# A change to a kernel

A Trainium2 kernel in Tile. Each change is traced through the code before it is run; then its result is given, and at the end why.

## The inputs

The reference program's inputs, by name, type and shape:

~~~text
L0_attn_x: float32 [8, 512, 128]
L0_attn_w_qkv: float32 [384, 128]
L0_attn_w_out: float32 [128, 128]
L0_ffn_ln1_g: float32 [128]
L0_ffn_ln1_b: float32 [128]
L0_ffn_ln2_g: float32 [128]
L0_ffn_ln2_b: float32 [128]
L0_ffn_w_qkv: float32 [128, 384]
L0_ffn_w_o: float32 [128, 128]
L0_ffn_w_gate: float32 [128, 8]
L0_ffn_w1: float32 [8, 128, 512]
L0_ffn_b1: float32 [8, 512]
L0_ffn_w2: float32 [8, 512, 128]
L0_ffn_b2: float32 [8, 128]
~~~

## The kernel

This version passes the check below. Lines that stand in the diff are not repeated here, as marked.

~~~python
from collections import deque
from contextlib import ExitStack
import concourse.bass as bass
import concourse.tile as tile
from concourse import mybir
from concourse.masks import make_identity
from concourse._compat import with_exitstack
F32 = mybir.dt.float32
BF16 = mybir.dt.bfloat16
AF = mybir.ActivationFunctionType
ALU = mybir.AluOpType
AX = mybir.AxisListType
PSUM = bass.MemoryType.PSUM
P = 128
# ... lines 15 to 28 stand in the diff
    tc: tile.TileContext,
    x: bass.AP,
    a_w_qkv: bass.AP,
    a_w_out: bass.AP,
    ln1_g: bass.AP,
    ln1_b: bass.AP,
    ln2_g: bass.AP,
    ln2_b: bass.AP,
    f_w_qkv: bass.AP,
    f_w_o: bass.AP,
    w_gate: bass.AP,
    w1: bass.AP,
    b1: bass.AP,
    w2: bass.AP,
    b2: bass.AP,
    out: bass.AP,
):
    nc = tc.nc
    cp = ctx.enter_context(tc.tile_pool(name="const", bufs=1))
    keep = ctx.enter_context(tc.tile_pool(name="keep", bufs=1))
# ... lines 49 to 81 stand in the diff
    for e in range(E):
        nc.gpsimd.memset(rev[:, :, e], float(E - e))
    NV = E * NF + 4
    rows = cp.tile([NV, P], F32, name="rows")
    nc.scalar.dma_start(rows[0 : E * NF, :], b1.rearrange("e (c p) -> (e c) p", p=P))
    for i, v in enumerate((ln1_g, ln1_b, ln2_g, ln2_b)):
        nc.scalar.dma_start(rows[E * NF + i : E * NF + i + 1, :], v.rearrange("(o p) -> o p", o=1))
    pr = small("prow")
    nc.tensor.transpose(pr[:, 0:NV], rows, ident[0:NV, 0:NV])
    cols = cp.tile([P, NV], F32, name="cols")
    nc.vector.tensor_copy(cols, pr[:, 0:NV])
    b1_sb = cols[:, 0 : E * NF].rearrange("p (e c) -> p e c", c=NF)
    lnp = cols[:, E * NF : NV]
    wg_sb = cp.tile([P, E], F32, name="wg_sb")
# ... lines 96 to 135 stand in the diff
            nc.vector.bn_aggr(mv[:, t, :], st[:, t, :])
        nc.gpsimd.tensor_scalar(rstd, mv[:, :, 1], EPS, None, ALU.add)
        nc.gpsimd.tensor_tensor(rstd, rstd, nhalf, ALU.pow)
        for t in range(NT):
            eng.tensor_scalar(
# ... lines 141 to 200 stand in the diff
                    py[:, t * P : (t + 1) * P], oT[:, t * P : (t + 1) * P], wo[L],
                    start=True, stop=True,
                )
# ... lines 204 to 234 stand in the diff
            for t in range(NT):
                nc.tensor.matmul(
                    pl[:, t * E : (t + 1) * E], xfT[:, b, t * P : (t + 1) * P], wg_sb,
                    start=True, stop=True,
                )
            lg, pr, mx, sm = g("lg"), g("pr"), g("gmx", 1), g("gsm", 1)
            nc.vector.tensor_copy(lg.rearrange("p t e -> p (t e)"), pl[:, 0 : NT * E])
# ... lines 242 to 248 stand in the diff
            cur, tops, hits = pr, [], []
            for k in range(2):
                m, hit, key = g(f"m{k}", 1), g(f"hit{k}"), g(f"key{k}", 1)
                nc.vector.tensor_reduce(out=m, in_=cur, axis=AX.X, op=ALU.max)
                nc.vector.tensor_tensor(hit, cur, bc(m), ALU.is_equal)
                nc.vector.tensor_tensor(hit, hit, rev, ALU.mult)
                nc.vector.tensor_reduce(out=key, in_=hit, axis=AX.X, op=ALU.max)
                nc.vector.tensor_tensor(hit, hit, bc(key), ALU.is_equal)
                tops.append(m)
                hits.append(hit)
                if k == 0:
                    cur = g("rest")
                    nc.vector.scalar_tensor_tensor(cur, hit, -2.0, pr, ALU.mult, ALU.add)
            nc.vector.tensor_tensor(tops[0], tops[0], tops[1], ALU.add)
            nc.vector.reciprocal(tops[0], tops[0])
# ... lines 264 to 518 stand in the diff
            nc.sync.dma_start(gT, gates_d[b])
            gb = mp.tile([P, E * S], F32, tag="gb", name=f"gb{b}")
            nc.sync.dma_start(
                gb, gates_d[b].rearrange("e s -> (e s)").partition_broadcast(P)
            )
            return gT, gb
        def hidden(b, e):
            hT = mp.tile([P, NF, S], F32, tag="hT", name=f"hT{b}_{e}", bufs=3)
            for c2 in range(NF // 2):
                t = big(f"h{b}_{e}_{c2}")
                for j in range(2):
                    c = 2 * c2 + j
                    nc.tensor.matmul(
                        t[:, j, :], w1_sb[:, e, c * P : (c + 1) * P], xfT[:, b, :],
                        start=True, stop=True,
                    )
                for j in range(2):
                    c = 2 * c2 + j
                    nc.scalar.activation(
                        hT[:, c, :], t[:, j, :], AF.Gelu_apprx_tanh, bias=b1_sb[:, e, c : c + 1], scale=1.0
                    )
            return hT
        gates = {0: load_gates(0)}
        hTs = {(0, 0): hidden(0, 0)}
        acc = None
        for b in range(B):
            if b + 1 < B:
                gates[b + 1] = load_gates(b + 1)
            gT, gb = gates.pop(b)
            acc = mp.tile([P, S], F32, tag="acc", name=f"acc{b}")
            pb = small(f"pb{b}")
            nc.tensor.matmul(pb, b2_sb, gT, start=True, stop=True)
            nc.scalar.copy(acc, pb)
            for e in range(E):
                nxt = (b, e + 1) if e + 1 < E else (b + 1, 0)
                if nxt[0] < B:
                    hTs[nxt] = hidden(*nxt)
                hT = hTs.pop((b, e))
                py = small(f"pe{b}_{e}")
                for c in range(NF):
                    nc.tensor.matmul(
                        py, w2_sb[:, e, c, :], hT[:, c, :], start=(c == 0), stop=(c == NF - 1)
                    )
                tmp = mp.tile([P, S], F32, tag="tmp", name=f"tmp{b}_{e}")
                nc.vector.tensor_tensor(tmp, py, gb[:, e * S : (e + 1) * S], ALU.mult)
                nc.gpsimd.tensor_tensor(acc, acc, tmp, ALU.add)
            pt = small(f"pf{b}")
            for t in range(NT):
                nc.tensor.transpose(pt[:, t * P : (t + 1) * P], acc[:, t * P : (t + 1) * P], ident)
            r = mp.tile([P, NT, D], F32, tag="rf", name=f"rf{b}")
            nc.vector.tensor_tensor(
                r.rearrange("p t d -> p (t d)"), pt, xsum[:, b].rearrange("p t d -> p (t d)"), ALU.add
            )
            y = mp.tile([P, NT, D], F32, tag="y", name=f"y{b}")
            layer_norm(mp, r, y, f"f{b}", nc.vector)
            nc.sync.dma_start(out[b].rearrange("(t p) d -> p t d", p=P), y)
_INS = [
    'L0_attn_x', 'L0_attn_w_qkv', 'L0_attn_w_out', 'L0_ffn_ln1_g', 'L0_ffn_ln1_b',
    'L0_ffn_ln2_g', 'L0_ffn_ln2_b', 'L0_ffn_w_qkv', 'L0_ffn_w_o', 'L0_ffn_w_gate',
    'L0_ffn_w1', 'L0_ffn_b1', 'L0_ffn_w2', 'L0_ffn_b2',
]
_OUTS = [((8, 512, 128), 'float32')]
def kernel(**inputs):
    import numpy as _np
    import concourse.bacc as _bacc
    import concourse.tile as _tile
    from concourse import mybir as _mybir
    from concourse.bass_utils import run_bass_kernel_spmd as _run
    nc = _bacc.Bacc("TRN2", target_bir_lowering=False, num_devices=1)
    arrays, args = {}, []
    for name in _INS:
        a = _np.ascontiguousarray(inputs[name])
        arrays[f"in_{name}_dram"] = a
        args.append(nc.dram_tensor(f"in_{name}_dram", a.shape, _mybir.dt.from_np(a.dtype), kind="ExternalInput").ap())
    for i, (shape, dtype) in enumerate(_OUTS):
        dt = _mybir.dt.from_np(_np.dtype(dtype))
        args.append(nc.dram_tensor(f"out_{i}_dram", shape, dt, kind="ExternalOutput").ap())
    with _tile.TileContext(nc) as tc:
        attn_moe_kernel(tc, *args)
    r = _run(nc, [arrays], core_ids=[0])
    got = tuple(r.results[0][f"out_{i}_dram"] for i in range(len(_OUTS)))
    return got[0]
~~~

## The check

Each version is built for the chip and then run in the instruction-level simulator with its race detector on. The run must end, and the outputs must be finite and agree with the reference within bounds. A version can fail by a data race, a semaphore race, a deadlock, NaN or inf, wrong values, a read of memory that it has not written, or a refusal by the build. The simulator fills memory that was never written with NaN and refuses most reads of bytes that still belong to an earlier tile. Tile gives a tile its slot at its first write; tiles of one tag take their slots in the order in which the code first writes them, while other ready work may be reordered; a deadlock over slots is found when the kernel is built.

## Change 1, to the kernel above

~~~diff
--- before.py
+++ after.py
@@ -15,14 +15,14 @@
 B, S, D = 8, 512, 128
 NT = S // P
 H, HD = 16, 8
-HG = 4
-NG = H // HG
+R = 4
 HP = 32
 E, F = 8, 512
 NF = F // P
 EPS = 1e-5
 NEG = -1e30
 SCALE = HD ** -0.5
+LAG = 16
 @with_exitstack
 def attn_moe_kernel(
     ctx: ExitStack,
@@ -49,33 +49,49 @@
     ps = ctx.enter_context(tc.tile_pool(name="ps", bufs=2, space=PSUM))
     dram = ctx.enter_context(tc.tile_pool(name="dram", bufs=1, space=bass.MemoryType.DRAM))
     def big(name):
-        return ps.tile([P, 2, 512], F32, tag="big", name=name, bufs=3)
+        return ps.tile([P, 2, 512], F32, tag="big", name=name, bufs=2)
     def small(name):
-        return ps.tile([P, 512], F32, tag="small", name=name, bufs=2)
+        return ps.tile([P, 512], F32, tag="small", name=name, bufs=4)
     ident = cp.tile([P, P], F32, name="ident")
     make_identity(nc, ident)
-    ident_b = cp.tile([P, P], BF16, name="ident_b")
-    nc.vector.tensor_copy(ident_b, ident)
-    mask_f = cp.tile([P, 2, 2, P], F32, name="mask_f")
-    nc.gpsimd.memset(mask_f, 0.0)
-    nc.gpsimd.affine_select(
-        out=mask_f[:, :, 0, :], in_=mask_f[:, :, 0, :], compare_op=ALU.is_ge, fill=NEG,
-        base=0, pattern=[[0, 2], [1, P]], channel_multiplier=-1,
+    masks = cp.tile([P, 2, 4, P], BF16, name="masks")
+    eye = cp.tile([P, 2, HP], BF16, name="eye")
+    with tc.tile_pool(name="mload", bufs=1) as ml:
+        mask_f = ml.tile([P, 2, 4, P], F32, name="mask_f")
+        eye_f = ml.tile([P, 2, HP], F32, name="eye_f")
+        nc.gpsimd.memset(mask_f, 0.0)
+        nc.gpsimd.memset(eye_f, 0.0)
+        for r in range(R):
+            g = slice(HP * r, HP * (r + 1))
+            nc.gpsimd.affine_select(
+                out=mask_f[g, 0], in_=mask_f[g, 0], compare_op=ALU.is_ge, fill=NEG,
+                base=0, pattern=[[-HP, 4], [1, P]], channel_multiplier=-1,
+            )
+            nc.gpsimd.affine_select(
+                out=mask_f[g, 1], in_=mask_f[g, 1], compare_op=ALU.is_ge, fill=NEG,
+                base=0, pattern=[[HP, 4], [-1, P]], channel_multiplier=1,
+            )
+            nc.gpsimd.affine_select(
+                out=eye_f[g], in_=eye_f[g], compare_op=ALU.not_equal, fill=1.0,
+                base=0, pattern=[[0, 2], [-1, HP]], channel_multiplier=1,
+            )
+        nc.vector.tensor_copy(
+            masks.rearrange("p a c m -> p (a c m)"), mask_f.rearrange("p a c m -> p (a c m)")
+        )
+        nc.vector.tensor_copy(eye.rearrange("p a i -> p (a i)"), eye_f.rearrange("p a i -> p (a i)"))
+    GT, LT = 0, 1
+    kmask = cp.tile([P, 4], F32, name="kmask")
+    nc.vector.tensor_reduce(
+        out=kmask, in_=ident.rearrange("p (r v d) -> p v r d", r=R, v=4), axis=AX.XY, op=ALU.add
     )
-    nc.gpsimd.affine_select(
-        out=mask_f[:, :, 1, :], in_=mask_f[:, :, 1, :], compare_op=ALU.is_ge, fill=NEG,
-        base=0, pattern=[[0, 2], [-1, P]], channel_multiplier=1,
+    augp = cp.tile([P, 4], F32, name="augp")
+    nc.vector.tensor_reduce(
+        out=augp, in_=ident.rearrange("p (r w d) -> p d w r", r=R, w=4)[:, 0], axis=AX.X, op=ALU.add
     )
-    mask = cp.tile([P, 4 * P], BF16, name="mask")
-    nc.vector.tensor_copy(mask, mask_f.rearrange("p a b k -> p (a b k)"))
-    aug4 = cp.tile([P, HG], F32, name="aug4")
-    nc.gpsimd.memset(aug4, 0.0)
-    nc.gpsimd.affine_select(
-        out=aug4, in_=aug4, compare_op=ALU.not_equal, fill=-1.0,
-        base=-HD, pattern=[[-HP, HG]], channel_multiplier=1,
-    )
-    aug = cp.tile([P, 1], F32, name="aug")
-    nc.vector.tensor_reduce(out=aug, in_=aug4, axis=AX.X, op=ALU.add)
+    aug = cp.tile([P, 4], F32, name="aug")
+    nc.vector.tensor_scalar(aug, augp, -1.0, None, ALU.mult)
+    def aug_of(v):
+        return (v + 2) % 4
     nhalf = cp.tile([P, NT], F32, name="nhalf")
     nc.gpsimd.memset(nhalf, -0.5)
     rev = cp.tile([P, NT, E], F32, name="rev")
@@ -96,40 +112,28 @@
     nc.scalar.dma_start(wg_sb, w_gate)
     b2_sb = cp.tile([E, D], F32, name="b2_sb")
     nc.scalar.dma_start(b2_sb, b2)
-    wq, wk, wv, wo = [], [], [], []
-    for L in range(2):
-        for lst, nm in ((wq, "wq"), (wk, "wk")):
-            t = cp.tile([P, H, HP], F32, name=f"{nm}{L}")
-            nc.gpsimd.memset(t, 0.0)
-            lst.append(t)
-        wv.append(cp.tile([P, D], F32, name=f"wv{L}"))
-        wo.append(cp.tile([P, D], F32, name=f"wo{L}"))
+    w_in = [cp.tile([P, 3, D], F32, name=f"w_in{L}") for L in range(2)]
+    wo = [cp.tile([P, D], F32, name=f"wo{L}") for L in range(2)]
     with tc.tile_pool(name="wload", bufs=1) as wl:
         w0 = wl.tile([P, 4, D], F32, name="w0")
         nc.sync.dma_start(w0[:, 0:3, :], a_w_qkv.rearrange("(c p) d -> p c d", p=P))
         nc.sync.dma_start(w0[:, 3, :], a_w_out)
-        w3 = wl.tile([P, 3, D], F32, name="w3")
-        nc.scalar.dma_start(w3, f_w_qkv.rearrange("d (c o) -> d c o", c=3))
+        nc.scalar.dma_start(w_in[1], f_w_qkv.rearrange("d (c o) -> d c o", c=3))
         nc.scalar.dma_start(wo[1], f_w_o)
         pw = small("pw")
         for c in range(4):
             nc.tensor.transpose(pw[:, c * P : (c + 1) * P], w0[:, c, :], ident)
-        nc.vector.tensor_copy(wq[0][:, :, 0:HD], pw[:, 0:P].rearrange("p (h d) -> p h d", h=H))
-        nc.vector.tensor_copy(wk[0][:, :, 0:HD], pw[:, P : 2 * P].rearrange("p (h d) -> p h d", h=H))
-        nc.scalar.copy(wv[0], pw[:, 2 * P : 3 * P])
+        nc.vector.tensor_copy(w_in[0].rearrange("p c o -> p (c o)"), pw[:, 0 : 3 * P])
         nc.scalar.copy(wo[0], pw[:, 3 * P : 4 * P])
-        nc.vector.tensor_copy(wq[1][:, :, 0:HD], w3[:, 0, :].rearrange("p (h d) -> p h d", h=H))
-        nc.vector.tensor_copy(wk[1][:, :, 0:HD], w3[:, 1, :].rearrange("p (h d) -> p h d", h=H))
-        nc.vector.tensor_copy(wv[1], w3[:, 2, :])
+    xsum = keep.tile([P, B, NT, D], F32, name="xsum")
+    xfT = keep.tile([P, B, S], F32, name="xfT")
     w1_sb = keep.tile([P, E, F], F32, name="w1_sb")
     w2_sb = keep.tile([P, E, NF, D], F32, name="w2_sb")
-    xsum = keep.tile([P, B, NT, D], F32, name="xsum")
-    xfT = keep.tile([P, B, S], F32, name="xfT")
     gates_d = dram.tile([B, E, S], F32, name="gates_d")
     def layer_norm(pool, src, dst, name, eng):
-        st = pool.tile([P, NT, 6], F32, tag="st", name=f"st_{name}")
-        mv = pool.tile([P, NT, 2], F32, tag="mv", name=f"mv_{name}")
-        rstd = pool.tile([P, NT], F32, tag="rstd", name=f"rstd_{name}")
+        st = pool.tile([P, NT, 6], F32, tag="st", name=f"st_{name}", bufs=2)
+        mv = pool.tile([P, NT, 2], F32, tag="mv", name=f"mv_{name}", bufs=2)
+        rstd = pool.tile([P, NT], F32, tag="rstd", name=f"rstd_{name}", bufs=2)
         for t in range(NT):
             nc.vector.bn_stats(st[:, t, :], src[:, t, :])
         for t in range(NT):
@@ -141,60 +145,74 @@
                 dst[:, t, :], src[:, t, :], mv[:, t, 0:1], rstd[:, t : t + 1],
                 ALU.subtract, ALU.mult,
             )
-    with tc.tile_pool(name="att", bufs=2) as ap:
+    with tc.tile_pool(name="att", bufs=2) as ap, tc.manual_schedule(
+        engines={mybir.EngineType.PE}
+    ):
         vbuf = []
         for i in range(2):
-            t = ap.tile([P, NT, H, HP], F32, name=f"vbuf{i}", bufs=1)
+            t = ap.tile([P, NT, R, 4, HP], F32, name=f"vbuf{i}", bufs=1)
             nc.gpsimd.memset(t, 0.0)
-            nc.gpsimd.memset(t[:, :, :, HD : HD + 1], 1.0)
+            for v in range(4):
+                c = 16 + v % 2
+                nc.gpsimd.memset(t[:, :, :, v, c : c + 1], 1.0)
             vbuf.append(t)
-        mxbuf = []
-        for i in range(3):
-            t = ap.tile([P, NT, P], F32, name=f"mxbuf{i}", bufs=1)
-            nc.gpsimd.memset(t, 0.0)
-            mxbuf.append(t)
-        xin, x1, actT, osb = {}, {}, {}, {}
+        mxbuf = {}
+        for vp in range(2):
+            for i in range(2):
+                t = ap.tile([P, NT, P], F32, name=f"mxbuf{vp}_{i}", bufs=1)
+                nc.gpsimd.memset(t, 0.0)
+                mxbuf[vp, i] = t
+        xin, x1, actT, osb, qc, kv = {}, {}, {}, {}, {}, {}
         def load_x(b):
-            xin[b] = ap.tile([P, NT, D], F32, tag="xin", name=f"xin{b}", bufs=3)
+            xin[b] = ap.tile([P, NT, D], F32, tag="xin", name=f"xin{b}")
             nc.sync.dma_start(xin[b], x[b].rearrange("(t p) d -> p t d", p=P))
-        load_x(0)
-        load_x(1)
-        def pre(L, b, vi):
-            a = ap.tile([P, S], F32, tag="actT", name=f"actT{L}_{b}", bufs=4)
-            actT[L, b] = a
+        def pre(L, b, n):
             if L == 0:
                 src = xin[b]
             else:
                 src = ap.tile([P, NT, D], F32, tag="xh", name=f"xh{b}")
                 layer_norm(ap, x1[b], src, f"a{b}", nc.gpsimd)
-                yield
+                yield 5
             pt = small(f"pt{L}_{b}")
             for t in range(NT):
                 nc.tensor.transpose(pt[:, t * P : (t + 1) * P], src[:, t, :], ident)
+            a = ap.tile([P, S], F32, tag="actT", name=f"actT{L}_{b}")
             if L == 0:
                 nc.scalar.copy(a, pt)
             else:
                 nc.scalar.activation(a, pt, AF.Identity, bias=lnp[:, 1:2], scale=lnp[:, 0:1])
-            yield
+            yield 2
+            pq, pk = small(f"pq{L}_{b}"), small(f"pk{L}_{b}")
+            nc.tensor.matmul(pq, w_in[L][:, 0, :], a, start=True, stop=True)
+            nc.tensor.matmul(pk, w_in[L][:, 1, :], a, start=True, stop=True)
+            q = ap.tile([P, S], F32, tag="qc", name=f"qc{L}_{b}")
+            k = ap.tile([P, 4, S], F32, tag="kv", name=f"kv{L}_{b}")
+            nc.scalar.copy(q, pq)
+            for v in range(4):
+                w = aug_of(v)
+                nc.scalar.activation(
+                    k[:, v, :], pk, AF.Identity, bias=aug[:, w : w + 1], scale=kmask[:, v : v + 1]
+                )
+            qc[L, b], kv[L, b] = q, k
+            yield 1
             pv = small(f"pvp{L}_{b}")
             for t in range(NT):
                 nc.tensor.matmul(
-                    pv[:, t * P : (t + 1) * P], a[:, t * P : (t + 1) * P], wv[L],
+                    pv[:, t * P : (t + 1) * P], a[:, t * P : (t + 1) * P], w_in[L][:, 2, :],
                     start=True, stop=True,
                 )
-            nc.vector.tensor_copy(
-                vbuf[vi].rearrange("p t h c -> p (t h) c")[:, :, 0:HD],
-                pv.rearrange("p (u d) -> p u d", d=HD),
-            )
-            osb[L, b] = ap.tile([P, NT, D], F32, tag="osb", name=f"osb{L}_{b}", bufs=3)
-            yield
+            vd = vbuf[n % 2].rearrange("p t r v c -> p (t r) v c")
+            vs = pv.rearrange("p (u i w d) -> p u i w d", i=2, w=2, d=HD)
+            for w in range(2):
+                nc.vector.tensor_copy(vd[:, :, w::2, HD * w : HD * (w + 1)], vs[:, :, :, w, :])
+            osb[L, b] = ap.tile([P, NT, D], F32, tag="osb", name=f"osb{L}_{b}")
         def project(L, b, resid, dst):
             po = small(f"po{L}_{b}")
             for t in range(NT):
                 nc.tensor.transpose(po[:, t * P : (t + 1) * P], osb[L, b][:, t, :], ident)
             oT = ap.tile([P, S], F32, tag="oT", name=f"oT{L}_{b}")
             nc.scalar.copy(oT, po)
-            yield
+            yield 2
             py = small(f"py{L}_{b}")
             for t in range(NT):
                 nc.tensor.matmul(
@@ -204,31 +222,29 @@
             nc.vector.tensor_tensor(
                 dst.rearrange("p t d -> p (t d)"), py, resid.rearrange("p t d -> p (t d)"), ALU.add
             )
-            yield
         def post0(b):
-            r = ap.tile([P, NT, D], F32, tag="r", name=f"r0_{b}")
+            r = ap.tile([P, NT, D], F32, tag="r", name=f"r0_{b}", bufs=1)
             yield from project(0, b, xin[b], r)
-            x1[b] = ap.tile([P, NT, D], F32, tag="x1", name=f"x1_{b}", bufs=3)
+            x1[b] = ap.tile([P, NT, D], F32, tag="x1", name=f"x1_{b}", bufs=4)
             layer_norm(ap, r, x1[b], f"o{b}", nc.gpsimd)
-            yield
         def post1(b):
-            r = ap.tile([P, NT, D], F32, tag="r", name=f"r1_{b}")
+            r = ap.tile([P, NT, D], F32, tag="r", name=f"r1_{b}", bufs=1)
             yield from project(1, b, x1[b], r)
             nc.gpsimd.tensor_tensor(xsum[:, b], x1[b], r, ALU.add)
             xh = ap.tile([P, NT, D], F32, tag="xh", name=f"xm{b}")
             layer_norm(ap, r, xh, f"m{b}", nc.gpsimd)
-            yield
+            yield 6
             pt = small(f"ptm{b}")
             for t in range(NT):
                 nc.tensor.transpose(pt[:, t * P : (t + 1) * P], xh[:, t, :], ident)
             nc.scalar.activation(
                 xfT[:, b, :], pt, AF.Identity, bias=lnp[:, 3:4], scale=lnp[:, 2:3]
             )
-            yield
+            yield 2
             yield from gating(b)
         def gating(b):
             def g(nm, w=E):
-                return ap.tile([P, NT, w], F32, tag=nm, name=f"{nm}{b}")
+                return ap.tile([P, NT, w], F32, tag=nm, name=f"{nm}{b}", bufs=1)
             def bc(t):
                 return t.to_broadcast([P, NT, E])
             pl = small(f"pl{b}")
@@ -242,7 +258,7 @@
             nc.vector.tensor_reduce(out=mx, in_=lg, axis=AX.X, op=ALU.max)
             nc.vector.tensor_tensor(lg, lg, bc(mx), ALU.subtract)
             nc.scalar.activation(pr, lg, AF.Exp)
-            yield
+            yield 2
             nc.vector.tensor_reduce(out=sm, in_=pr, axis=AX.X, op=ALU.add)
             nc.vector.reciprocal(sm, sm)
             nc.vector.tensor_tensor(pr, pr, bc(sm), ALU.mult)
@@ -264,255 +280,216 @@
             nc.vector.tensor_tensor(hits[0], hits[0], hits[1], ALU.add)
             nc.vector.tensor_tensor(pr, pr, hits[0], ALU.mult)
             nc.vector.tensor_tensor(pr, pr, bc(tops[0]), ALU.mult)
-            yield
+            yield 6
             pg = small(f"pg{b}")
             for t in range(NT):
-                nc.tensor.matmul(
-                    pg[0:E, t * P : (t + 1) * P], pr[:, t, :], ident, start=True, stop=True
-                )
+                nc.tensor.transpose(pg[0:E, t * P : (t + 1) * P], pr[:, t, :], ident)
             gT = ap.tile([E, S], F32, tag="gT", name=f"gT{b}")
             nc.vector.tensor_copy(gT, pg[0:E, :])
             nc.sync.dma_start(gates_d[b], gT)
-            yield
-        class Unit:
-            def __init__(self, n, L, b, g, vi):
-                self.L, self.b, self.g, self.v = L, b, g, vbuf[vi]
-                self.name = f"{L}_{b}_{g}"
-                self.mx = mxbuf[n % 3]
-                self.pt = []
-            def qk(self):
-                L, a = self.L, actT[self.L, self.b]
-                t = big(f"qk{self.name}")
-                for i, w in enumerate((wq[L], wk[L])):
-                    nc.tensor.matmul(
-                        t[:, i, :], w[:, self.g * HG : (self.g + 1) * HG, :].rearrange("p h c -> p (h c)"),
-                        a, start=True, stop=True,
+        def a_tiles(L):
+            if L == 0:
+                return [
+                    ([(0, 0, 0, P), (1, P, 0, 2 * P)], [(GT, 0, 2, 2 * P), (LT, P, 1, 0)],
+                     [(0, 1, 0, P), (1, 1, P, 2 * P)]),
+                    ([(2, 0, P, 2 * P), (3, 2 * P, 2 * P, 2 * P)],
+                     [(GT, P, 2, 2 * P), (LT, 0, 2, 2 * P)], [(2, 2, 0, 2 * P)]),
+                ]
+            return [
+                ([(0, 0, 0, P), (1, P, 0, 2 * P)], [(GT, 0, 2, 2 * P)],
+                 [(0, 1, 0, P), (1, 1, P, 2 * P)]),
+                ([(2, 0, 0, 3 * P)], [(GT, 2 * P, 1, 0)], [(2, 1, 0, 3 * P)]),
+                ([(3, 0, 0, 4 * P)], [(GT, 3 * P, 1, 0)], [(3, 1, 0, 4 * P)]),
+            ]
+        def b_tiles(L):
+            if L == 0:
+                return [
+                    ([(0, 0, 0, 2 * P), (1, 2 * P, P, 2 * P)],
+                     [(LT, 0, 2, 2 * P), (GT, P, 2, 2 * P)]),
+                    ([(2, 0, 2 * P, 2 * P), (3, 2 * P, 3 * P, P)],
+                     [(LT, 0, 2, 2 * P), (GT, P, 1, 0)]),
+                ]
+            return [
+                ([(0, 0, 0, 4 * P)], [(LT, 0, 1, 0)]),
+                ([(1, 0, P, 3 * P)], [(LT, 0, 1, 0)]),
+                ([(2, 0, 2 * P, 2 * P), (3, 2 * P, 3 * P, P)], [(LT, 0, 2, 2 * P)]),
+            ]
+        def scores(dst, r, lhs, rhs, parts, masked):
+            g = slice(HP * r, HP * (r + 1))
+            ops = []
+            for n, (blk, c0, o0, w) in enumerate(parts):
+                ops.append(lambda blk=blk, c0=c0, o0=o0, w=w, n=n: nc.tensor.matmul(
+                    dst[:, c0 : c0 + w], lhs[g, blk * P : (blk + 1) * P], rhs[g, o0 : o0 + w],
+                    start=(n == 0), stop=False,
+                ))
+            for m, (kind, c0, n, step) in enumerate(masked):
+                for c in range(4):
+                    s0 = c0 + HP * c
+                    if n == 1:
+                        o, e = dst[:, s0 : s0 + HP], eye[g, 0, :]
+                    else:
+                        o = dst.rearrange("p (n w) -> p n w", w=step)[:, 0:2, s0 : s0 + HP]
+                        e = eye[g]
+                    ops.append(lambda o=o, e=e, c=c, kind=kind, last=(
+                        m == len(masked) - 1 and c == 3
+                    ): nc.tensor.matmul(
+                        o, masks[g, kind, c, :], e, start=False, stop=last,
+                    ))
+            return ops
+        class Pair:
+            def __init__(self, n, L, b, vp):
+                self.L, self.b, self.vp = L, b, vp
+                self.name = f"{L}_{b}_{vp}"
+                self.vb = vbuf[n % 2]
+                self.mx = mxbuf[vp, n % 2]
+                self.pt = {}
+                nA = len(a_tiles(L))
+                self.steps = [(vv, i, pr) for vv in range(2) for i in range(nA) for pr in range(2)]
+            def a_ops(self, k):
+                vv, i, pr = self.steps[k]
+                v = 2 * self.vp + vv
+                parts, masked, reds = a_tiles(self.L)[i]
+                t = big(f"sa{self.name}_{k}")
+                ops = [
+                    scores(t[:, j, :], 2 * pr + j, qc[self.L, self.b],
+                           kv[self.L, self.b][:, v, :], parts, masked)
+                    for j in range(2)
+                ]
+                def after():
+                    c = 8 * aug_of(v)
+                    m = self.mx.rearrange("p q (r c) -> p r q c", c=HP)[:, 2 * pr : 2 * pr + 2, :, c]
+                    for q0, nq, c0, w in reds:
+                        nc.vector.tensor_reduce(
+                            out=m[:, :, q0 : q0 + nq],
+                            in_=t[:, :, c0 : c0 + w] if nq == 1
+                            else t.rearrange("p j (q k) -> p j q k", q=nq),
+                            axis=AX.X, op=ALU.max,
+                        )
+                return ops, after
+            def b_ops(self, k):
+                vv, i, pr = self.steps[k]
+                pr = 1 - pr
+                v = 2 * self.vp + vv
+                parts, masked = b_tiles(self.L)[i]
+                w = parts[-1][1] + parts[-1][3]
+                if (vv, i) not in self.pt:
+                    self.pt[vv, i] = ap.tile(
+                        [P, R, w], F32, tag=f"p{i}_{w}", name=f"p{self.name}_{vv}_{i}",
+                        bufs=3 if i == 0 else 2
                     )
-                self.qT = ap.tile([P, S], F32, tag="qT", name=f"qT{self.name}", bufs=3)
-                self.kT = ap.tile([P, S], F32, tag="kT", name=f"kT{self.name}", bufs=3)
-                nc.scalar.copy(self.qT, t[:, 0, :])
-                nc.scalar.activation(self.kT, t[:, 1, :], AF.Identity, bias=aug, scale=1.0)
-            def a_steps(self):
-                if self.L == 0:
-                    return [(self.a_win, (i, pr)) for i in range(2) for pr in range(2)]
-                return [(self.a_causal, (q, pr)) for q in ((0, 1), (2,), (3,)) for pr in range(2)]
-            def mx_out(self, pr, q0, nq):
-                v = self.mx[:, q0 : q0 + nq, :].rearrange("p q (h c) -> p h q c", c=HP)
-                return v[:, 2 * pr : 2 * pr + 2, :, HD]
-            def a_win(self, half, pr):
-                t = big(f"sa{self.name}_{half}_{pr}")
-                off = P if half == 0 else 0
-                w = 4 * P - off
-                for j in range(2):
-                    nc.tensor.matmul(t[:, j, 0:w], ident_b, mask[:, off:], start=True, stop=False)
-                for i in range(2):
-                    qb = 2 * half + i
-                    k0 = max(0, qb - 1) * P
-                    k1 = (qb + 1) * P
-                    c0 = max(0, i * 2 * P - off)
+                pt = self.pt[vv, i]
+                ts = [small(f"sb{self.name}_{k}_{j}") for j in range(2)]
+                ops = [
+                    scores(ts[j], 2 * pr + j, kv[self.L, self.b][:, v, :], self.qm, parts, masked)
+                    for j in range(2)
+                ]
+                def after():
                     for j in range(2):
-                        r = slice(HP * (2 * pr + j), HP * (2 * pr + j + 1))
-                        nc.tensor.matmul(
-                            t[:, j, c0 : c0 + k1 - k0],
-                            self.qT[r, qb * P : (qb + 1) * P], self.kT[r, k0:k1],
-                            start=False, stop=(i == 1),
+                        nc.scalar.activation(
+                            pt[:, 2 * pr + j, :], ts[j][:, 0:w], AF.Exp, scale=SCALE
                         )
-                if half == 0:
-                    nc.vector.tensor_reduce(
-                        out=self.mx_out(pr, 0, 1), in_=t[:, :, 0:P], axis=AX.X, op=ALU.max
-                    )
-                    nc.vector.tensor_reduce(
-                        out=self.mx_out(pr, 1, 1), in_=t[:, :, P : 3 * P], axis=AX.X, op=ALU.max
-                    )
-                else:
-                    nc.vector.tensor_reduce(
-                        out=self.mx_out(pr, 2, 2),
-                        in_=t.rearrange("p j (q k) -> p j q k", q=2), axis=AX.X, op=ALU.max,
-                    )
-            def a_causal(self, qbs, pr):
-                t = big(f"sa{self.name}_{qbs[0]}_{pr}")
-                c0 = 0
-                for qb in qbs:
-                    w = (qb + 1) * P
-                    for j in range(2):
-                        r = slice(HP * (2 * pr + j), HP * (2 * pr + j + 1))
-                        nc.tensor.matmul(
-                            t[:, j, c0 : c0 + w],
-                            self.qT[r, qb * P : (qb + 1) * P], self.kT[r, 0:w],
-                            start=True, stop=False,
-                        )
-                    for j in range(2):
-                        nc.tensor.matmul(
-                            t[:, j, c0 + w - P : c0 + w], ident_b, mask[:, P : 2 * P],
-                            start=False, stop=True,
-                        )
-                    c0 += w
-                c0 = 0
-                for qb in qbs:
-                    w = (qb + 1) * P
-                    nc.vector.tensor_reduce(
-                        out=self.mx_out(pr, qb, 1), in_=t[:, :, c0 : c0 + w], axis=AX.X, op=ALU.max
-                    )
-                    c0 += w
+                return ops, after
             def b_prep(self):
                 pm = small(f"pm{self.name}")
                 for q in range(NT):
                     nc.tensor.transpose(pm[:, q * P : (q + 1) * P], self.mx[:, q, :], ident)
                 self.qm = ap.tile([P, S], F32, tag="qm", name=f"qm{self.name}")
-                nc.vector.tensor_tensor(self.qm, pm, self.qT, ALU.add)
-            def key_tiles(self):
-                if self.L == 0:
-                    return [
-                        [(0, 0, 0, 2 * P), (1, 2 * P, P, 2 * P)],
-                        [(2, 0, 2 * P, 2 * P), (3, 2 * P, 3 * P, P)],
-                    ]
-                return [
-                    [(0, 0, 0, 4 * P)],
-                    [(1, 0, P, 3 * P)],
-                    [(2, 0, 2 * P, 2 * P), (3, 2 * P, 3 * P, P)],
-                ]
-            def b_steps(self):
-                return [(self.b_tile, (i, pr)) for i in range(len(self.key_tiles())) for pr in range(2)]
-            def b_tile(self, i, pr):
-                blocks = self.key_tiles()[i]
-                w = blocks[-1][1] + blocks[-1][3]
-                if pr == 0:
-                    self.pt.append(
-                        ap.tile([P, HG, w], F32, tag=f"p{i}_{w}", name=f"p{self.name}_{i}",
-                                bufs=2)
-                    )
-                pt = self.pt[i]
-                t = big(f"sb{self.name}_{i}_{pr}")
-                win = self.L == 0
-                if win:
-                    for j in range(2):
-                        nc.tensor.matmul(t[:, j, 0:w], ident_b, mask[:, 0:w], start=True, stop=False)
-                for kb, c0, q0, n in blocks:
-                    for j in range(2):
-                        r = slice(HP * (2 * pr + j), HP * (2 * pr + j + 1))
-                        nc.tensor.matmul(
-                            t[:, j, c0 : c0 + n],
-                            self.kT[r, kb * P : (kb + 1) * P], self.qm[r, q0 : q0 + n],
-                            start=not win, stop=win and kb == blocks[-1][0],
-                        )
-                    for j in range(0 if win else 2):
-                        nc.tensor.matmul(
-                            t[:, j, c0 : c0 + P], ident_b, mask[:, 0:P], start=False, stop=True
-                        )
-                nc.scalar.activation(pt[:, 2 * pr : 2 * pr + 2, :], t[:, :, 0:w], AF.Exp, scale=SCALE)
-            def c(self):
-                po = small(f"pc{self.name}")
-                where = {}
-                for i, blocks in enumerate(self.key_tiles()):
-                    for kb, c0, q0, n in blocks:
-                        where[kb] = (i, c0, q0, n)
-                def mm(kb, q0, n, start, stop):
-                    i, c0, f0, _ = where[kb]
-                    for j in range(HG):
-                        nc.tensor.matmul(
-                            po[HP * j : HP * (j + 1), q0 : q0 + n],
-                            self.v[:, kb, self.g * HG + j, :],
-                            self.pt[i][:, j, c0 + q0 - f0 : c0 + q0 - f0 + n],
-                            start=start, stop=stop,
-                        )
-                if self.L == 0:
-                    mm(0, 0, P, True, True)
-                    for qb in range(1, NT):
-                        mm(qb - 1, qb * P, P, True, False)
-                        mm(qb, qb * P, P, False, True)
-                else:
-                    for kb in range(NT):
-                        mm(kb, kb * P, S - kb * P, kb == 0, kb == NT - 1)
-                self.oT = ap.tile([P, S], F32, tag="oh", name=f"oh{self.name}")
-                nc.scalar.copy(self.oT, po)
-                self.pt = None
+                nc.vector.tensor_tensor(self.qm, pm, qc[self.L, self.b], ALU.add)
+            def c(self, vv):
+                v = 2 * self.vp + vv
+                if vv == 0:
+                    self.po = small(f"pc{self.name}")
+                for i, (parts, _) in enumerate(b_tiles(self.L)):
+                    for n, (kb, c0, q0, w) in enumerate(parts):
+                        first = vv == 0 and i == 0 and n == 0
+                        last = vv == 1 and kb == NT - 1
+                        for r in range(R):
+                            nc.tensor.matmul(
+                                self.po[HP * r : HP * (r + 1), q0 : q0 + w],
+                                self.vb[:, kb, r, v, :], self.pt[vv, i][:, r, c0 : c0 + w],
+                                start=first, stop=last,
+                            )
+                if vv == 1:
+                    self.oT = ap.tile([P, S], F32, tag="oh", name=f"oh{self.name}")
+                    nc.scalar.copy(self.oT, self.po)
+                    self.pt = None
             def d(self):
                 tr = small(f"tr{self.name}")
                 for q in range(NT):
                     nc.tensor.transpose(
                         tr[:, q * P : (q + 1) * P], self.oT[:, q * P : (q + 1) * P], ident
                     )
-                v = tr.rearrange("p (u c) -> p u c", c=HP)
-                rs = ap.tile([P, NT * HG, 1], F32, tag="rs", name=f"rs{self.name}")
-                nc.vector.reciprocal(rs, v[:, :, HD : HD + 1])
-                o = osb[self.L, self.b][:, :, self.g * HG * HD : (self.g + 1) * HG * HD]
+                u = tr.rearrange("p (u c) -> p u c", c=HP)
+                rs = ap.tile([P, NT * R, 2, 1], F32, tag="rs", name=f"rs{self.name}")
+                nc.vector.reciprocal(rs[:, :, :, 0], u[:, :, 16:18])
+                o = osb[self.L, self.b].rearrange("p q (r v d) -> p (q r) v d", r=R, v=4)
                 nc.vector.tensor_tensor(
-                    o.rearrange("p q (h d) -> p q h d", d=HD),
-                    tr.rearrange("p (q h c) -> p q h c", q=NT, c=HP)[:, :, :, 0:HD],
-                    rs.rearrange("p (q h) o -> p q h o", h=HG).to_broadcast([P, NT, HG, HD]),
-                    ALU.mult,
+                    o[:, :, 2 * self.vp : 2 * self.vp + 2, :],
+                    u[:, :, 0:16].rearrange("p u (v d) -> p u v d", v=2),
+                    rs.to_broadcast([P, NT * R, 2, HD]), ALU.mult,
                 )
-        sets = [s for i in range(B + 1) for s in ((0, i), (1, i - 1)) if 0 <= s[1] < B]
-        units = [
-            Unit(n * NG + g, L, b, g, n % 2) for n, (L, b) in enumerate(sets) for g in range(NG)
-        ]
-        bg = deque()
-        done = set()
-        def job(key, gen):
-            yield from gen
-            done.add(key)
-        def step():
-            while bg:
+        sets = [(0, 0), (0, 1)]
+        for b in range(B):
+            if b + 2 < B:
+                sets.append((0, b + 2))
+            sets.append((1, b))
+        pairs, events = [], {}
+        def at(t, f):
+            events.setdefault(t, []).append(f)
+        def run(gen):
+            def go(t):
                 try:
-                    next(bg[0])
-                    return
+                    at(t + next(gen), go)
                 except StopIteration:
-                    bg.popleft()
-        def need(key):
-            while key not in done:
-                step()
-        bg.append(job(("pre", sets[0]), pre(*sets[0], 0)))
-        need(("pre", sets[0]))
-        units[0].qk()
-        n_units = len(units)
-        for i in range(n_units + 2):
-            ua = units[i] if i < n_units else None
-            ub = units[i - 1] if 0 <= i - 1 < n_units else None
-            uc = units[i - 2] if 0 <= i - 2 < n_units else None
-            if ua is not None and ua.g == 0:
-                n = i // NG
-                if n < len(sets) and sets[n][0] == 0 and sets[n][1] + 2 < B:
-                    load_x(sets[n][1] + 2)
-                if n in (0, 1):
-                    if n == 0:
-                        nc.sync.dma_start(w1_sb, w1.rearrange("e d f -> d e f"))
-                    else:
-                        nc.sync.dma_start(w2_sb, w2.rearrange("e (c p) d -> p e c d", p=P))
-            if ua is not None and ua.g == 2 and i // NG + 1 < len(sets):
-                n = i // NG + 1
-                bg.append(job(("pre", sets[n]), pre(*sets[n], n % 2)))
-            a = deque(ua.a_steps()) if ua is not None else deque()
-            bb = deque(ub.b_steps()) if ub is not None else deque()
-            if a:
-                f, args = a.popleft()
-                f(*args)
-            if ub is not None:
-                ub.b_prep()
-            k = 0
-            while a or bb:
-                if bb:
-                    f, args = bb.popleft()
-                    f(*args)
-                if a:
-                    f, args = a.popleft()
-                    f(*args)
-                if k == 1 and uc is not None:
-                    uc.c()
-                if k >= 1:
-                    step()
-                k += 1
-            if i + 1 < n_units:
-                nu = units[i + 1]
-                need(("pre", (nu.L, nu.b)))
-                nu.qk()
-            if uc is not None:
-                if k <= 1:
-                    uc.c()
-                uc.d()
-                if uc.g == NG - 1:
-                    bg.append(job(("post", (uc.L, uc.b)), (post0, post1)[uc.L](uc.b)))
-        while bg:
-            step()
+                    pass
+            return go
+        atiles, t = [], 0
+        for n, (L, b) in enumerate(sets):
+            n_tiles = len(a_tiles(L)) * 4
+            if n > 0:
+                at(max(t - (9 if (L, b) == (1, 0) else 13), 0), run(pre(L, b, n)))
+            if L == 0 and n > 0:
+                at(max(t - 40, 0), lambda _, b=b: load_x(b))
+            for vp in range(2):
+                p = Pair(n, L, b, vp)
+                pairs.append(p)
+                atiles += [(p, k) for k in range(n_tiles)]
+                t += n_tiles
+                at(t + 1, lambda _, p=p: p.b_prep())
+                at(t + LAG, lambda _, p=p: p.c(0))
+                at(t + LAG + 1, lambda _, p=p: p.c(1))
+                at(t + LAG + 2, lambda _, p=p: p.d())
+                if vp == 1:
+                    at(t + LAG + 4, run((post0, post1)[L](b)))
+        at(20, lambda _: nc.sync.dma_start(w1_sb, w1.rearrange("e d f -> d e f")))
+        at(30, lambda _: nc.sync.dma_start(w2_sb, w2.rearrange("e (c p) d -> p e c d", p=P)))
+        load_x(0)
+        for _ in pre(*sets[0], 0):
+            pass
+        T = len(atiles)
+        t = 0
+        while t < T + LAG or any(k >= t for k in events):
+            for f in events.pop(t, []):
+                f(t)
+            lists, afters = [], []
+            if t < T:
+                p, k = atiles[t]
+                o, f = p.a_ops(k)
+                lists += o
+                afters.append(f)
+            if 0 <= t - LAG < T:
+                p, k = atiles[t - LAG]
+                o, f = p.b_ops(k)
+                lists += o
+                afters.append(f)
+            lists = [deque(o) for o in lists]
+            while any(lists):
+                for o in lists:
+                    if o:
+                        o.popleft()()
+            for f in afters:
+                f()
+            t += 1
     with tc.tile_pool(name="moe", bufs=2) as mp:
         def load_gates(b):
             gT = mp.tile([E, S], F32, tag="gTl", name=f"gTl{b}")
~~~

### Trace

1. Hunks in order.
- Constants: HG and NG go; R=4 and LAG=16 arrive.
- PSUM tags: "big" goes from 3 to 2 bufs, "small" from 2 to 4.
- Masks become `masks` (bf16), `eye`, `kmask`, `augp`, `aug`.
- Padded weights are replaced by `w_in`.
- `st`, `mv` and `rstd` get bufs=2.
- The `att` pool runs under `tc.manual_schedule(engines={mybir.EngineType.PE})`. `vbuf` stays two persistent tiles, `mxbuf` becomes four, `xin` drops from bufs=3 to the pool default 2, `osb` from 3 to 2, and x1 rises to 4. Tags `qc` and `kv` are new.
- Generators now yield step delays.
- `Unit` becomes `Pair`, and an event table drives the steps.

2. PSUM space. "big" is [P,2,512] fp32, 2 banks × 2 bufs = 4. "small" is 1 bank × 4 = 4. The total is 8 of 8 banks.

3. SBUF is near the limit, so bytes per partition, padded to 32.
- const: ident 512, masks 2048, eye 128, kmask/augp/aug/nhalf 128, rev 128, rows 512, cols 160, wg 32, b2 512, w_in 3072, wo 1024 = 8256.
- keep: four of 16384 = 65536.
- att: vbuf 16384, mxbuf 8192, xin 4096, norm stats 320, xh+actT+qc 12288, kv 16384, osb+oT 8192, r 2048, x1 8192, gating 832, gT 4096, p0_512 3×8192=24576, p1_384 12288, p2_384 12288, qm+oh 8192, rs 256 = 138624.
- Sum 212416 against about 212,800. It fits by about 400 bytes, with `mload` and `wload` closed before `att`.

4. Row tiles in one bank? `scores(t[:, j, :], 2 * pr + j, ...)` takes lhs, masks and eye all from `g = slice(HP * r, ...)`, so each bank sees one row group. `ts[j]` is a bank each. In `c`, K is 128 and the four r differ only in output quadrant. The Trainium skill's PSUM page forbids different row tiles writing one bank at once; here none do.

5. Written bits. Tile 0 of L=0 starts cols 0..127 with start=True, which clears the whole bank; part 1 at 128..383 then finds clear bits and overwrites. Masks add on set bits: GT at columns 0 and 256 (`w=step`=256), LT at 128. The reductions read 0..383 only. In `c`, kb=0 starts cols 0..255, kb=1 adds on 128..255 and overwrites 256..383, and kb=3 adds on 384..511. The second vv adds throughout. Sound.

6. Shapes. `vd[:, :, w::2, ...]` is [P,16,2,8], as is `vs[:, :, :, w, :]` (512 = 16·2·2·8). `kmask` reduces [P,4,4,8] over XY to [P,4]; `augp` reduces [P,4,4] to [P,4]. The mask matmul is lhsT [32,128], rhs [32,2,32], out [128,2,32]. These agree.

7. Event times. `n_tiles = len(a_tiles(L)) * 4` is 8 for L=0 and 12 for L=1. Sets are (0,0),(0,1),(0,2),(1,0),..., with starts T0=0, T1=16, T2=32, T3=48. For set 0, vp=0 ends at t=8: b_prep at 9, c(0) at 24, c(1) at 25, d at 26. vp=1 ends at 16: b_prep at 17, c at 32 and 33, d at 34, post0(0) at 36. b_ops for set 0 run at steps 16..31, after each b_prep, so `self.qm` exists.

8. pre for set 1 starts at step 3 and needs xin1. pre for set 2 is `at(max(t - 13, 0), run(pre(L, b, n)))` = step 19: transposes of xin[2] at 19, q/k at 21, v at 22.

9. When does xin[2] arrive? load_x(0) comes first; load_x(1) is at max(16-40,0)=0 and load_x(2) at max(32-40,0)=0. The line `xin[b] = ap.tile([P, NT, D], F32, tag="xin", name=f"xin{b}")` now has two slots. xin0 and xin1 take them; the DMA into xin2 must wait for xin0's release, which follows every accessor.

10. Last accessor of xin0: `yield from project(0, b, xin[b], r)`, whose residual add reads `py` and `resid`. post0(0) begins at step 36 with the `po` transposes, yields 2, and issues py and the add at step 38.

11. Can the step-38 work happen before xin2 is loaded? PE is held in written order by the manual schedule. The transposes `nc.tensor.transpose(pt[...], src[:, t, :], ident)` for set 2 at step 19 read xin2 and stand before the py matmuls of step 38. So PE at step 19 waits for the xin2 DMA, that DMA waits for xin0's release, and that waits for py on PE behind step 19. This is a closed cycle.

12. Does the cycle hang on the PE order alone? Set 2 has n=2 and writes `vbuf[n % 2]` = vbuf[0] at step 22. Set 0's `self.vb` is also vbuf[0], read by c at 24, 25, 32 and 33. vbuf is one persistent tile, so those reads follow the step-22 write in traced order. Hence set 0's c depends on set 2's v, on actT of set 2, on xin2. osb[0,0], po, py and xin0's release depend on that c. The loop closes even with PE free to reorder. Without the slot cycle, set 0 would use set 2's V in both pairs: wrong values.

13. Remaining places. kv has 2 bufs: set 2's k copies at 21 wait for kv of set 0, read until step 31, so pk holds a small slot meanwhile. With pc at 24 and two ts tiles, that is exactly 4. Tight, but the free pool covers it. qc of set 0 is done at b_prep 17. p0 with 3 bufs covers the step-24 overlap. The affine_selects on partition slices assume a slice-relative channel index; the Trainium skill does not say.

14. Weighing. No refusal is visible in spaces, shapes or operands. The xin slot cycle is certain on every schedule and is met when the build assigns slots. The vbuf overwrite would give wrong values but lies behind it. The forecast is a deadlock among xin2's load, the step-19 transposes and post0(0).

Verdict before the run: it deadlocks (chance of passing: 3 in 100).

### Result

The version deadlocked.

~~~text
DeadlockException: Deadlock detected!
Tile xin2_230 (needed by I-231, InstDMACopy from kernel.py::168) is waiting for a slot of tag 'xin' of pool 'att' (bufs=2); all of that tag's slots are held by xin0_200, xin1_228.
If the tiles on a line above must be live at the same time, raise bufs= for their tag or give some of them another tag.
  line 573, in kernel: with _tile.TileContext(nc) as tc:
~~~

## Trying a fix

Step 11 found the message's cycle: xin2_230 wants a slot of tag xin, and xin0_200 and xin1_228 hold its two. Step 12's early vbuf write closes the same loop. A repair needs a third xin slot, paid for by gT, and a later V.

~~~diff
--- before.py
+++ after.py
@@ -165,5 +165,5 @@
         xin, x1, actT, osb, qc, kv = {}, {}, {}, {}, {}, {}
         def load_x(b):
-            xin[b] = ap.tile([P, NT, D], F32, tag="xin", name=f"xin{b}")
+            xin[b] = ap.tile([P, NT, D], F32, tag="xin", name=f"xin{b}", bufs=3)
             nc.sync.dma_start(xin[b], x[b].rearrange("(t p) d -> p t d", p=P))
         def pre(L, b, n):
@@ -195,5 +195,5 @@
                 )
             qc[L, b], kv[L, b] = q, k
-            yield 1
+            yield 16
             pv = small(f"pvp{L}_{b}")
             for t in range(NT):
@@ -285,5 +285,5 @@
             for t in range(NT):
                 nc.tensor.transpose(pg[0:E, t * P : (t + 1) * P], pr[:, t, :], ident)
-            gT = ap.tile([E, S], F32, tag="gT", name=f"gT{b}")
+            gT = ap.tile([E, S], F32, tag="gT", name=f"gT{b}", bufs=1)
             nc.vector.tensor_copy(gT, pg[0:E, :])
             nc.sync.dma_start(gates_d[b], gT)
~~~

Set 2 loads before post0(0). Its V moves from step 22 to 37, after set 0's last c at 33 and before its own first c at 56; later sets keep that order. Two actT slots still suffice. The third xin slot costs the 2048 bytes that gT returns, so about 400 stay free. The main risk is pk holding one of four small slots while kv waits; an unseen value fault is the other. A pass is likelier than not. Chance of passing: 70 in 100.

The patched version stopped with an error in the simulator.

~~~text
RuntimeError: I-1032: start=False matmul into pc0_0_0_1027 accumulates into some of its elements and overwrites others (their has_written bits differ): an earlier matmul of the group wrote a different footprint
~~~

### A second try, on top of the first

The first try's cause was right: the slot cycle is gone, since the version now builds and runs, and a fault it hid shows. I-1032 accumulates and overwrites in one matmul into pc0_0_0_1027, the `po` of set 0, vp 0. In `c`, for L=0, kb=0 starts columns 0..255 and sets their bits. kb=1 then covers 128..383: its first 128 columns add and its last 128 overwrite. Step 5 took that mix as sound, but the check refuses it; kb=2 at 256..511 repeats it. The new single pass over `b_tiles` set it off. A repair can put whole matmuls on one kind of bit. Taking kb=0 and kb=2 first fills 0..255 and 256..511, then kb=1 and kb=3 only add. In `scores` the parts are disjoint and the masks fall on written columns.

~~~diff
--- before.py
+++ after.py
@@ -400,7 +400,9 @@
                 if vv == 0:
                     self.po = small(f"pc{self.name}")
-                for i, (parts, _) in enumerate(b_tiles(self.L)):
-                    for n, (kb, c0, q0, w) in enumerate(parts):
-                        first = vv == 0 and i == 0 and n == 0
+                tiles = enumerate(b_tiles(self.L))
+                blocks = [(i, part) for i, (parts, _) in tiles for part in parts]
+                for half in range(2):
+                    for i, (kb, c0, q0, w) in blocks[half::2]:
+                        first = vv == 0 and kb == 0
                         last = vv == 1 and kb == NT - 1
                         for r in range(R):
~~~

For L=0 each matmul of `c` now meets bits all clear or all set. For L=1 kb=0 still writes all 512 columns first, so the rest add. kb=3 stays last and keeps the stop; the second vv adds throughout. Sums are only reordered, and no tile or byte is added. What remains is a fault in code the run has not reached: the L=1 steps, gating or the values. By the code the masks and channels agree, so a pass is likely. Chance of passing: 80 in 100.

The patched version passed the check.

The last hunk is all that differs between the refused run and the passing one; the first try's three hunks ran only together, and nothing ran on a chip. The slot cycle and the `vbuf` overwrite are cured; `gT` gives up its second slot. "A repair needs a third xin slot" is too strong: `post0` could reload x for its residual. Reordering `c` meets the simulator's rule; by the Trainium skill's PSUM page a chip decides element by element, so for a chip that hunk cures no fault: it quiets the check and changes only the order of sums.

## Why change 1 failed

A slot is reused only after its holder's last accessor, and the message names the two holders that had not reached theirs. Before the change, `xin` had three slots, and `pre` was queued only once the set two back had finished its `c`; for L=0, `c` also wrote each query block apart.

The second fault's rule is the simulator's: one matmul with `start=False`, issued as in this kernel, may not add to some elements and overwrite others.

On a chip. The build stops while the instructions are being ordered, so no program exists and nothing reaches a chip.

The trace in hindsight. Steps 9 to 11 decided it, with step 12 adding a cycle that needs no PE order. The byte sum of 212416, the eight PSUM banks and the step numbers 19, 22, 24, 36 and 38 stand on a recount.

Step 5's "Sound" for `c` holds by the chip's written-bits but not for this check, which refuses a mixed matmul. The slot deadlock hid it until the first try ran.

The overwrite of `vbuf[0]` at step 22 is absent from the patched version, where the write falls at 37. Its wrong values were not run alone.

Step 11 leans on how the manual schedule holds PE, which the runs do not isolate. Step 13's "the free pool covers it" and its open affine_select index gave no fault in the passing run, which left both as they were.

To carry over. When a rewrite lowers the `bufs` of a tag, or moves the first writes or last uses of its tiles, count the tiles first written before the first release, and check whether that release waits, through data, engine order or a shared persistent buffer, for work that needs the tile still without a slot. When it merges accumulation groups, the simulator also asks that each matmul with `start=False`, issued as in this kernel, meet written-bits that are all set or all clear; a chip takes a mix.
